# A change to a kernel

A Trainium2 kernel in raw Bass. Each change is traced through the code before it is run; then its result is given, and at the end why.

## The inputs

From the reference program:

~~~python
kernel_name = 'mk_xattn_ffn_d1_seqx_r8_88a702'
~~~

The reference program's inputs, by name, type and shape:

~~~text
x: float32 [1, 1024, 128]
ctx_1024: float32 [1, 6404, 128]
L0_xattn_Wq: float32 [128, 128]
L0_xattn_bq: float32 [128]
L0_xattn_Wk: float32 [128, 128]
L0_xattn_bk: float32 [128]
L0_xattn_Wv: float32 [128, 128]
L0_xattn_bv: float32 [128]
L0_xattn_Wo: float32 [128, 128]
L0_xattn_bo: float32 [128]
L0_ffn_ln1_w: float32 [128]
L0_ffn_ln1_b: float32 [128]
L0_ffn_ln2_w: float32 [128]
L0_ffn_ln2_b: float32 [128]
L0_ffn_Wqkv: float32 [128, 384]
L0_ffn_bqkv: float32 [384]
L0_ffn_Wo: float32 [128, 128]
L0_ffn_bo: float32 [128]
L0_ffn_gate_W: float32 [128, 8]
L0_ffn_fc1_w: float32 [8, 512, 128]
L0_ffn_fc1_b: float32 [8, 512]
L0_ffn_fc2_w: float32 [8, 128, 512]
L0_ffn_fc2_b: float32 [8, 128]
~~~

## The kernel

This version passes the check below. Parts that the changes do not touch are left out, as marked.

~~~python
from contextlib import ExitStack
import numpy as np
import concourse.bass as bass
from concourse import mybir
F32 = mybir.dt.float32
BF16 = mybir.dt.bfloat16
F32R = mybir.dt.float32r
U32 = mybir.dt.uint32
I32 = mybir.dt.int32
ALU = mybir.AluOpType
ACT = mybir.ActivationFunctionType
AX = mybir.AxisListType
P = 128
D = 128
H, HD = 16, 8
N = 1024
NB = N // P
SK = 6404
KT = SK // P
TAIL = SK - KT * P
HG = 4
NG = H // HG
QH = 512
NHALF = N // QH
UNITS = NG * NHALF
QB = QH // P
PAIRS = HG // 2
SPLIT = 2
TERMS = SPLIT * SPLIT * HD
MROWS = 3
ROWS = TERMS + MROWS
PARTS = 3
PROD = PARTS * PARTS * HD
ROWS1 = 96
ROWS2 = ROWS1 + PARTS
SKP = KT * P + 32
VC = HD + 1
STEP = 3
CW = 512
CHUNKS = -(-SK // CW)
KRING = 6
VG = -(-KT // 4)
E, F, FC = 8, 512, 4
SCALE = float(np.float32(1.0) / np.sqrt(np.float32(HD)))
EPS = 1e-5
TILES = HG * QB
SLOTS = 2
AHEAD = 2
SPU = 1 + HG * KT
APU = 1 + KT
LAG = 3
LAST = UNITS - 1
cwidth = lambda c: min(CW, SK - c * CW)
def order1():
    key_pieces = lambda c: [("kp", c, 0), ("kp", c, 1), ("k", c)]
    items = [("ln", 0), ("nx", 0)] + key_pieces(0) + [("xt", 0), ("kl", 0)] + key_pieces(1) + [("q", 0), ("ql", 0)]
    items += [("kl", 1)] + key_pieces(2) + [("kl", 2)] + key_pieces(3) + [("kl", 3)]
    halves = {(1, 6): ("ln", 1), (2, 4): ("nx", 1), (2, 7): ("xt", 1), (3, 1): ("q", 1), (3, 4): ("ql", 1)}
    slot = lambda u, i, x: [(w, u, i) + divmod(x, PAIRS) for w in ("hi", "lo")]
    for c in range(CHUNKS):
        tiles = min(4, KT - 4 * c)
# ... lines 62 to 71 left out
    items += [("parts", 0), ("vt", 0)]
    side = [(u, i, x) for u in range(1, UNITS) for i in range(CHUNKS) for x in range(QB * PAIRS)]
    held = []
    def take(weight):
        got = []
        while side and weight > 0:
            u, i, x = side.pop(0)
            got += slot(u, i, x)
            weight -= 1 if i < CHUNKS - 1 else 0.5
# ... lines 81 to 84 left out
            if (i, x) == (0, 2):
                held.append(("rows", u - 1))
        return got
    items += take(3) + [held.pop()] + take(2 * LAG - 3)
    for u in range(UNITS):
        for kt in range(KT):
            a, b = take(1), take(1)
            before = ("values",) + ((u, kt - 1) if kt else (u - 1, KT - 1))
            if u == LAST:
                early = EARLY_MAXIMA.get(kt, [])
                items += [("pair", u, kt, 0)] + early[:1] + [("pair", u, kt, 1)] + early[1:] + held
                items += [before + (x,) for x in ((2,) if kt else (0, 1))]
            else:
                items += [("score", u, kt, 0)] + a[:1] + [("score", u, kt, 1)] + a[1:]
                if kt or u:
                    items.append(before + (0,))
                items += [("score", u, kt, 2)] + b[:1] + [("score", u, kt, 3)] + b[1:] + held
                if kt or u:
                    items.append(before + (1,))
            held.clear()
            if u and kt == 0:
                items.append(("end", u - 1))
            if kt == 0:
                items.append(("tail", u))
            if u and kt == 1:
                held.append(("out", u - 1))
            if u == UNITS - 1 and kt in WAY_AT:
                items.append(("way", WAY_AT.index(kt)))
    return items + [("values", LAST, KT - 1, 2), ("end", LAST), ("out", LAST)]
WAY_AT = (3, 4, 11, 12)
EARLY_FROM = 20
def early_maxima():
    tiles = []
    for g in range(NG):
        slots = [("m0", g, (qb, t)) for qb in range(QB) for t in range(PAIRS)]
        tiles += [slots[0:2]] + [[x] for x in slots[2:]]
        tiles[-1].append(("m0parts", g))
        if g == 1:
            tiles.insert(len(tiles) - len(slots) + 2, [("m0rows", 0)])
    assert EARLY_FROM + len(tiles) <= KT
    return {EARLY_FROM + k: x for k, x in enumerate(tiles)}
EARLY_MAXIMA = early_maxima()
M0 = [x for kt in EARLY_MAXIMA for x in EARLY_MAXIMA[kt] if x[0] != "m0parts"]
M0_USE = {x: n for n, x in enumerate(M0)}
ITEMS1 = order1()
SLOTTED1 = [x for x in ITEMS1 if x[0] in ("hi", "rows", "out")]
USE1 = {x: n for n, x in enumerate(SLOTTED1)}
maxima_use = lambda u: USE1["rows", u]
output_use = lambda u: USE1["out", u]
PROJ = [({"kp": "k", "vp": "v"}.get(x[0], x[0]), x[1]) for x in ITEMS1
        if x[0] in ("vt", "nx", "xt") or x[0] in ("kp", "vp") and x[2] == 0]
PROJ_USE = {x: n for n, x in enumerate(PROJ)}
score_bank = lambda n: 4 + n % 3
PAIR_SLOTS = ((2, 4), (4, 6))
pair_slot = lambda kt, t: slice(*PAIR_SLOTS[(PAIRS * kt + t) % 2])
pair_exps = lambda p: SPU * LAST + 2 * (p + 1) + (p >= PAIRS)
TAIL_BANK = 6
EARLY = (6, 7, 4, 5, 6, 7)
proj_bank = lambda x: (EARLY + (6, 7))[min(PROJ_USE[x], len(EARLY) + PROJ_USE[x] % 2)]
USES0 = CHUNKS * QB * PAIRS
use_bank = lambda n: 2 * (n % 3 if n < USES0 else n % SLOTS)
def unit2(u):
    half, g = divmod(u, NG)
    return g, half
def kts2(half):
    return (half + 1) * QB
def slots2(half):
    return [(qb, t, c) for qb in range(QB) for t in range(PAIRS) for c in range(half + 1)]
def width2(half, qb, c):
    return ((qb + 1) * P, True) if c == half else (QH, False)
def cols2(half, kt):
    return max(0, kt - half * QB) * P
POST_PORTS = (0, 1, 3, 4, 6, 7)
WAY_PORTS = (0, 1, 4, 5, 6)
POST_AT = (1, 4, 7, 11, 14, 18, 23, 26)
def order2():
    HANDOVER = 200
    pe = lambda columns, passes=1: passes * columns / 1.8
    vector = lambda columns: 65 + columns / 0.96
    scalar = lambda columns: 50 + columns / 1.2
    side = [("rows", u, 0) for u in range(1, NG)]
    for u in range(NG, UNITS):
        side += [("max", u, x) for x in slots2(u // NG)]
        if u > NG:
            side.insert(len(side) - len(slots2(u // NG)) + AHEAD, ("rows", u - 1, 0))
    side.append(("rows", UNITS - 1, 0))
    main = [(w, u, x) for u in range(UNITS) for kt in range(kts2(u // NG) + 1)
            for w, x in ([("score", (kt, t)) for t in range(PAIRS)] if kt < kts2(u // NG) else [])
            + ([("values", kt - 1)] if kt else [])]
    way = [(0, 1800), (2500, 2000), (6000, 3500), (10500, 3500), (15500, 700), (18000, 1500), (20500, 2100)]
    staging = 16000
    items, now, dve, act = [], 0.0, 0.0, 0.0
    slot, scores = [0.0, 0.0], [0.0] * 3
    ready, exps, oa, outs = {("rows", 0): 0.0}, {}, {}, []
    ready.update({("parts", u): 0.0 for u in range(NG)})
    post = [(10000, 1500), (14000, 2000), (20000, 3500), (26000, 1500), (30000, 3000), (36000, 4500),
            (42000, 800), (46000, 800)]
    stage = post_stage = 0
    post_start = None
    while side or main:
        if post_start is not None and post_stage < len(post) and now >= post_start + post[post_stage][0]:
            items.append(("post", post_stage, 0))
            if post_stage in POST_PORTS:
                now = max(now, slot[0]) + 900
            dve = max(dve, now) + post[post_stage][1]
            if post_stage in POST_PORTS:
                slot = [slot[1], dve + HANDOVER]
            post_stage += 1
            continue
        if stage < len(way) and now >= way[stage][0]:
            items.append(("way", stage, 0))
            if stage in WAY_PORTS:
                now = max(now, slot[0]) + 900
            dve = max(dve, now) + way[stage][1]
            if stage in WAY_PORTS:
                slot = [slot[1], dve + HANDOVER]
            stage += 1
            continue
        starts = []
        free = slot[0]
        if outs and main[:1] != [] and oa[outs[0]] <= now or outs and not main:
            starts.append((max(now, free, oa[outs[0]]) - 1, 0, ("out", outs[0], 0)))
        if side and not (side[0][0] == "rows" and side[0][1] < NG and main and main[0][1] < side[0][1] - 1):
            w, u, t = side[0]
            after = ready["parts", u] if w == "rows" else 0.0
            if u == NG and w == "max" and t == (0, 0, 0):
                after = way[-1][0] + staging
            starts.append((max(now, free, after), 1, side[0]))
        if main:
            w, u, x = main[0]
            half = u // NG
            if w == "score" and ("rows", u) in ready:
                starts.append((max(now, scores[0], ready["rows", u]), 2, main[0]))
            if w == "values":
                starts.append((max(now, exps[u, x]), 2, main[0]))
        start, _, item = min(starts)
        items.append(item)
        w, u, x = item
        half = u // NG
        start = max(start, now)
        if w in ("max", "rows", "out"):
            if w == "max":
                w0, diagonal = width2(half, x[0], x[2])
                now = start + 60 + pe(w0)
                now += 300 * diagonal
                dve = max(dve, now + HANDOVER) + vector(2 * w0)
                if x == slots2(half)[-1]:
                    ready["parts", u] = dve + 1500
            if w == "rows":
                now = start + pe(QH, 2)
                dve = max(dve, now + HANDOVER) + vector(2 * QH)
                act = max(act, now + HANDOVER) + scalar(2 * QH)
                ready["rows", u] = max(act, dve) + HANDOVER
            if w == "out":
# ... lines 239 to 241 left out
                if u == NG - 1:
                    assert stage == len(way)
                    post_start = now
            slot = [slot[1], (max(dve, act) if w == "rows" else dve) + HANDOVER]
            if w != "out":
                side.pop(0)
        else:
            main.pop(0)
# ... lines 250 to 256 left out
            else:
                now = start + pe(columns, 4) + 60
                if x == kts2(half) - 1:
                    act = max(act, now + HANDOVER) + scalar(QH)
                    oa[u] = act + HANDOVER
                    outs.append(u)
    return items + [("out", u, 0) for u in outs]
ITEMS2 = order2()
SLOTTED2 = [x for x in ITEMS2 if x[0] in ("max", "rows", "out") or x[0] == "post" and x[1] in POST_PORTS
            or x[0] == "way" and x[1] in WAY_PORTS]
USE2 = {x: n for n, x in enumerate(SLOTTED2)}
def build(nc, A):
    ctx = ExitStack()
    with ctx:
        def sb(name, shape, dt=F32):
            return ctx.enter_context(nc.sbuf_tensor(name, shape, dt))
        def sem(name):
            return ctx.enter_context(nc.semaphore(name))
        ps = ctx.enter_context(nc.psum_tensor("ps", [P, 8, 512], F32))
        ACC = 7
        way0 = 2 * (output_use(UNITS - 2) % SLOTS)
        assert way0 == 0
        kparts = nc.dram_tensor("kparts", [SPLIT, P, SK], F32, kind="Internal").ap()
        qparts = nc.dram_tensor("qparts", [SPLIT, P, N], F32, kind="Internal").ap()
        k2parts = nc.dram_tensor("k2parts", [SPLIT, P, N], F32, kind="Internal").ap()
        q2parts = nc.dram_tensor("q2parts", [SPLIT, P, N], F32, kind="Internal").ap()
        def shared(*tensors):
            with ExitStack() as held:
                return [held.enter_context(nc.sbuf_tensor(*t)) for t in tensors]
        FLAT = 2 * PAIRS * SK * 2
# ... lines 287 to 302 left out
        TK = sb("TK", [P, NG, PAIRS, P], F32R)
        Vf = sb("Vf", [P, KT * H * VC + 32])
        V = Vf[:, 0:KT * H * VC].rearrange("p (t h c) -> p t h c", t=KT, h=H)
        V2 = V[:, 0:NB, :, :]
        VTAIL = sb("VTAIL", [P, NG, P])
        qf, q3 = shared(("qf", [P, N], F32), ("q3", [P, SPLIT, N], F32R))
        PR = sb("PR", [P, STEP, HG, QH])
        PRf = PR[:, :, :, :].rearrange("k a h q -> k (a h q)")
        PTAIL = sb("PTAIL", [P, QH])
        OA = sb("OA", [P, QH])
        OX = sb("OX", [P, NB, D])
        X = sb("X", [P, NB, D])
        Z = sb("Z", [P, NB, D])
        NX = sb("NX", [P, NB, D])
        XT = sb("XT", [P, N])
        PM = sb("PM", [P, HG, QB, CHUNKS])
# ... lines 319 to 324 left out
        RD = sb("RD", [P, QB, HG])
# ... lines 326 to 355 left out
        def split_place(half, k):
            base = w0 if half else 2 * H * QH
            a = base + 2 * k * (1 + SPLIT) * QH
            return (flat[:, a:a + 2 * QH].bitcast(F32),
                    flat[:, a + 2 * QH:a + 2 * (1 + SPLIT) * QH].bitcast(F32R).rearrange("p (j n) -> p j n", j=SPLIT))
        splits = [[split_place(half, k) for k in range(2)] for half in range(NHALF)]
        half_blocks = [slice(half * QB, (half + 1) * QB) for half in range(NHALF)]
        ctx_in = [sem(f"ctx_in{c}") for c in range(CHUNKS)]
        names = """x_in0 x_in1 wkv_in wq_in wv_in ident_in const_in late_in q3stored keys_in0 keys_in1 qu_in0 qu_in1 qu_in2 tk_in
            k_proj k_h k_l v_proj v_out ones_set key_ones q_zero ln_var ln_sqrt xn_ready xt_psum xt_ready q_proj q_f32 q_h
            q_l p1_ready p1_free max_parts shift_rows shift2_rows s_ready exp_done av_done acc_copied
            warm_set chain y_ready nx_ready nxt_psum nxt_ready v2_proj ot_psum ot_ready
            x_added qk_proj qk_f32 q2_h q2_l k2_h k2_l fixed2 m0_ready m0_free m0_parts causal v2_out q2stored k2stored q2_in0
            q2_in1 k2_in0 k2_in1 moe_in swapped_in n2_ready gate_d gate_e dg_ready post_psum post_read h_psum h_gelu
            g_psum h_gated h_used yt_copied yo_psum out_ready out_done""".split()
        S = {n: sem(n) for n in names}
# ... lines 372 to 385 left out
        for k in WAY_PORTS:
            n = BASE1 + USE2["way", k, 0]
            ways[1][k] = ((2 * (n % 2), 2 * (n % 2) + 1), S["p1_ready"], n + 1, S["p1_free"], n + 1)
        PORTS = [[], []]
# ... lines 390 to 394 left out
        def queries_out(eng, half):
            eng.wait_ge(S["q_l"], half + 1)
            q = slice(half * QH, (half + 1) * QH)
            eng.dma_start(qparts[:, :, q].rearrange("j p n -> p j n"), q3[:, :, q].bitcast(F32))\
               .then_inc(S["q3stored"], 16)
            eng.wait_ge(S["q3stored"], 16 * (half + 1))
        def queries_in(eng, u):
            g, half = divmod(u, NHALF)
            for i in range(SPLIT):
                src = qparts[i, g * HG * HD:(g + 1) * HG * HD, half * QH:(half + 1) * QH]\
                    .rearrange("(t r d) n -> r d t n", t=PAIRS, d=HD)
                for j in range(SPLIT):
                    for r in range(2):
                        row = 64 * r + (SPLIT * j + i) * HD
                        eng.dma_start(QU[row:row + HD, u % 3, :, :].bitcast(F32), src[r]).then_inc(qu_in[u % 3], 16)
# ... lines 410 to 412 left out
            def put(dst, src, s):
                sp.dma_start(dst, src).then_inc(s, 16)
# ... lines 415 to 428 left out
            def stage_keys(g, a, w, s):
                for j in range(SPLIT):
                    src = kparts[j, g * HG * HD:(g + 1) * HG * HD, a:a + w]\
                        .rearrange("(t r d) n -> r d t n", t=PAIRS, d=HD)
                    for i in range(SPLIT):
                        for r in range(2):
                            row = 64 * r + (SPLIT * j + i) * HD
                            put(keys[g % 2][row:row + HD, :, a:a + w].bitcast(F32), src[r], s)
            def stage_tail():
                for j in range(SPLIT):
                    src = kparts[j, :, KT * P:SK].rearrange("(g t r d) n -> t r d g n", g=NG, t=PAIRS, d=HD)
                    for i in range(SPLIT):
                        for h in range(HG):
                            t, r = divmod(h, 2)
                            row = 64 * r + (SPLIT * j + i) * HD
                            put(TK[row:row + HD, :, t, 32 * h:32 * h + TAIL].bitcast(F32), src[t, r], S["tk_in"])
            def store_keys(c):
                sp.wait_ge(S["k_l"], c + 1)
                a, w = c * CW, cwidth(c)
                put(kparts[:, :, a:a + w].rearrange("j p n -> p j n"), K3[:, c % KRING, :, 0:w].bitcast(F32), kstored[c % KRING])
            def first_stage(c):
                sp.wait_ge(kstored[c % KRING], 16 * (c // KRING + 1))
                stage_keys(0, c * CW, cwidth(c), first_keys[c])
# ... lines 452 to 508 left out
        def _(pool):
# ... lines 510 to 539 left out
            def fixed_rows(dst, value):
                for r in range(2):
                    for t in range(0, H // 2, 2):
                        pool.memset(dst[64 * r + TERMS:64 * r + 64, t:t + 2, :].bitcast(F32), value)\
                            .then_inc(S["fixed2"], 1)
            pool.wait_ge(S["av_done"], APU * (UNITS - 2))
            fixed_rows(Q20, 0.0)
# ... lines 547 to 551 left out
            fixed_rows(K21, 1.0)
            pool.wait_ge(S["fixed2"], 32)
            for what, u, x in ITEMS2:
                if what != "score" or x[1] != PAIRS - 1:
# ... lines 556 to 566 left out
        def _(act):
            def ln_sqrt(n, blocks=slice(0, NB)):
                act.wait_ge(S["ln_var"], n)
                act.activation(sd[:, blocks], ve[:, blocks], ACT.Sqrt).then_inc(S["ln_sqrt"], 1)
            def exp_tile(n, dst, src):
                act.wait_ge(S["s_ready"], n + 1)
                act.activation(dst, src, ACT.Exp).then_inc(S["exp_done"], 1)
# ... lines 574 to 640 left out
            def post(k, half):
                if k == 5:
                    act.wait_ge(S["gate_d"], half + 1)
                    act.activation(gts[:, 1, half_blocks[half]], gts[:, 0, half_blocks[half]], ACT.Exp)\
                       .then_inc(S["gate_e"], 1)
            for what, u, x in ITEMS2:
                if what == "way":
                    if u == 5:
                        for k, t in enumerate(("q2", "k2")):
# ... lines 650 to 689 left out
        def _(dve):
            chained = [0]
            maxima_out = [0]
            def link(ins):
                chained[0] += 1
                ins.then_inc(S["chain"], 1)
                dve.wait_ge(S["chain"], chained[0])
            variances = [0]
            def layernorm_statistics(src, blocks=slice(0, NB)):
                bs = range(blocks.start, blocks.stop)
                for b in bs:
                    i = dve.bn_stats(st[:, b, :], src[:, b, :])
                link(i)
                for b in bs:
                    i = dve.bn_aggr(mv[:, b, :], st[:, b, :])
                link(i)
                dve.tensor_scalar(ve[:, blocks], mv[:, blocks, 1], EPS, None, ALU.add).then_inc(S["ln_var"], 1)
                variances[0] += 1
                dve.wait_ge(S["ln_var"], variances[0])
            def refine(r, t, v):
                link(dve.tensor_tensor(t, r, r, ALU.mult))
                link(dve.tensor_tensor(t, t, v, ALU.mult))
                link(dve.tensor_scalar(t, t, -0.5, 1.5, ALU.mult, ALU.add))
                link(dve.tensor_tensor(r, r, t, ALU.mult))
            def layernorm_rows(src, dst, last, blocks=slice(0, NB), root=None):
                bs = range(blocks.start, blocks.stop)
                v, r, t = ve[:, blocks], rs[:, blocks], nt[:, blocks]
                if root is not None:
                    dve.wait_ge(S["ln_sqrt"], root)
                    link(dve.reciprocal(r, sd[:, blocks]))
                else:
                    link(dve.tensor_scalar(t.bitcast(I32), v.bitcast(I32), 1, None, ALU.logical_shift_right))
                    link(dve.tensor_scalar(r.bitcast(I32), t.bitcast(I32), -1.0, 1597463007.0, ALU.mult, ALU.add))
                    refine(r, t, v)
                    refine(r, t, v)
                refine(r, t, v)
                for b in bs:
                    i = dve.tensor_scalar(dst[:, b, :], src[:, b, :], mv[:, b, 0:1], rs[:, b:b + 1],
                                          ALU.subtract, ALU.mult)
                last(i)
            def over_rows(dst, in0, row, op, blocks=slice(0, NB)):
                n = blocks.stop - blocks.start
                return dve.tensor_tensor(dst[:, blocks, :], in0[:, blocks, :],
                                         row[:, None, :].to_broadcast([P, n, D]), op)
            def three_parts(dst):
                for part in range(PARTS - 1):
                    link(dve.tensor_copy(dst[:, :, :, part], C32[:, :, :]))
                    link(dve.tensor_tensor(C32[:, :, :], C32[:, :, :], dst[:, :, :, part], ALU.subtract))
                return dve.tensor_copy(dst[:, :, :, PARTS - 1], C32[:, :, :])
            def negated_maxima_parts(partial):
                link(dve.tensor_reduce(C32[:, :, :], partial, AX.X, ALU.max, negate=True))
                three_parts(C3).then_inc(S["max_parts"], 1)
                maxima_out[0] += 1
                dve.wait_ge(S["max_parts"], maxima_out[0])
            def normalise(g, half, bank, n):
                dve.wait_ge(S["p1_ready"], n)
                t = ps[:, bank, :].rearrange("p (b h c) -> p b h c", b=QB, c=32)
                link(dve.reciprocal(RD[:, :, :], t[:, :, :, HD]))
                o = OX[:, half * QB:(half + 1) * QB, g * HG * HD:(g + 1) * HG * HD]
                dve.tensor_tensor(o.rearrange("p b (h d) -> p b h d", d=HD), t[:, :, :, 0:HD],
                                  RD[:, :, :, None].to_broadcast([P, QB, HG, HD]), ALU.mult)\
                   .then_inc(S["p1_free"], 1)
            v2b = rows["bv2"][:, :].rearrange("p (h d) -> p h d", d=HD)
            def way(half):
                port = ways[half]
                n = output_use(UNITS - 2 + half)
                normalise(NG - 1, half, 2 * (n % 2), n + 1)
                dve.wait_ge(S["p1_free"], n + 1)
                blocks = half_blocks[half]
                columns = slice(half * QH, (half + 1) * QH)
                over_rows(OX, OX, rows["bv"], ALU.add, blocks).then_inc(S["nx_ready"], 1)
                over_rows(X, X, rows["bo"], ALU.add, blocks).then_inc(S["nx_ready"], 1)
                bank, ready, count, read, freed = port[0]
                dve.wait_ge(ready, count)
                dve.tensor_copy(XT[:, columns], ps[:, bank[0], :]).then_inc(read, 1)
                yield
                bank, ready, count, read, freed = port[1]
                dve.wait_ge(S["nx_ready"], 3 * half + 2)
                dve.wait_ge(ready, count)
                xs = X[:, blocks, :].rearrange("p b d -> p (b d)")
                dve.tensor_tensor(xs, xs, ps[:, bank[0], :], ALU.add).then_inc(read, 1)
                dve.wait_ge(read, freed)
                layernorm_statistics(X, blocks)
                yield
                layernorm_rows(X, Z, link, blocks)
                layernorm_statistics(Z, blocks)
                yield
                layernorm_rows(Z, NX, link, blocks)
                link(over_rows(NX, NX, rows["l1w"], ALU.mult, blocks))
                over_rows(NX, NX, rows["l1b"], ALU.add, blocks).then_inc(S["nx_ready"], 1)
                yield
                bank, ready, count, read, freed = port[4]
                dve.wait_ge(ready, count)
                dve.tensor_copy(XT[:, columns], ps[:, bank[0], :]).then_inc(read, 1)
                yield
                (fq, qparts2), (fk, kparts2) = splits[half]
                bank, ready, count, read, freed = port[5]
                dve.wait_ge(ready, count)
                dve.tensor_scalar(fq, ps[:, bank[0], :], cols[:, 2:3], SCALE, ALU.add, ALU.mult)
                dve.tensor_scalar(fk, ps[:, bank[1], :], cols[:, 3:4], None, ALU.add).then_inc(read, 1)
                if half == 0:
                    dve.wait_ge(read, freed)
                    for t, f, parts in (("q2", fq, qparts2), ("k2", fk, kparts2)):
                        dve.tensor_copy(parts[:, 0, :], f).then_inc(S[t + "_h"], 1)
                else:
                    yield
                for t, f, parts in (("q2", fq, qparts2), ("k2", fk, kparts2)):
                    dve.wait_ge(S[t + "_h"], half + 1)
                    dve.tensor_tensor(parts[:, 1, :], f, parts[:, 0, :].bitcast(F32), ALU.subtract).then_inc(S[t + "_l"], 1)
                bank, ready, count, read, freed = port[6]
                dve.wait_ge(ready, count)
                dve.wait_ge(S["av_done"], APU * (UNITS - 1) + (half + 1) * QB)
                dve.tensor_tensor(V2[:, blocks, :, 0:HD], ps[:, bank[0], :].rearrange("p (t h d) -> p t h d", t=QB, d=HD),
                                  v2b[:, None, :, :].to_broadcast([P, QB, H, HD]), ALU.add).then_inc(read, 1)
                yield
            second = way(1)
            dve.memset(exp_warm[:, :], 1.0).then_inc(S["warm_set"], 1)
            dve.wait_ge(S["wkv_in"], 32)
            for item in ITEMS1:
                what, u = item[:2]
                if what == "ln":
                    dve.wait_ge(x_in[u], 16)
                    layernorm_statistics(X, half_blocks[u])
                if what == "nx":
                    layernorm_rows(X, NX, lambda i: i.then_inc(S["xn_ready"], 1), half_blocks[u], u + 1)
                if what == "xt":
                    dve.wait_ge(S["xt_psum"], u + 1)
                    dve.tensor_copy(XT[:, u * QH:(u + 1) * QH], ps[:, proj_bank(("nx", u)), :]).then_inc(S["xt_ready"], 1)
                if what == "q":
                    q = slice(u * QH, (u + 1) * QH)
                    dve.wait_ge(S["q_proj"], u + 1)
                    dve.tensor_scalar(qf[:, q], ps[:, proj_bank(("xt", u)), :], cols[:, 0:1], SCALE,
                                      ALU.add, ALU.mult).then_inc(S["q_f32"], 1)
                if what == "ql":
# ... lines 824 to 870 left out
                if what == "out" and u == UNITS - 2:
                    dve.wait_ge(S["late_in"], 16 * 17)
                    for _ in way(0):
                        pass
            def post(half):
                ports = iter(PORTS[half])
                blocks = half_blocks[half]
                columns = slice(half * QH, (half + 1) * QH)
                def port():
                    bank, ready, n, read, count = next(ports)
                    dve.wait_ge(ready, n)
                    return bank, read, count
                link(over_rows(Z, Z, rows["bo2"], ALU.add, blocks))
                bank, read, _ = port()
                dve.tensor_copy(XT[:, columns], ps[:, bank, :]).then_inc(read, 1)
                yield
                bank, read, count = port()
                zs = Z[:, blocks, :].rearrange("p b d -> p (b d)")
                dve.tensor_tensor(zs, zs, ps[:, bank, :], ALU.add).then_inc(read, 1)
                dve.wait_ge(read, count)
                layernorm_statistics(Z, blocks)
                yield
                layernorm_rows(Z, NX, link, blocks)
                link(over_rows(NX, NX, rows["l2w"], ALU.mult, blocks))
                over_rows(NX, NX, rows["l2b"], ALU.add, blocks).then_inc(S["n2_ready"], 1)
                yield
                bank, read, _ = port()
                dve.tensor_copy(XT[:, columns], ps[:, bank, :]).then_inc(read, 1)
                link(dve.tensor_tensor(X[:, blocks, :], X[:, blocks, :], Z[:, blocks, :], ALU.add))
                yield
                bank, read, count = port()
                dve.tensor_copy(dgr[:, blocks, :], ps[:, bank, 0:QB * E].rearrange("p (b e) -> p b e", e=E))\
                   .then_inc(read, 1)
                dve.wait_ge(read, count)
                bs = range(blocks.start, blocks.stop)
                for b in bs:
                    i = dve.max(top[:, b, :], dgr[:, b, :])
                link(i)
                for b in bs:
                    i = dve.max_index(topi[:, b, :], top[:, b, :], dgr[:, b, :])
                link(i)
                dve.tensor_tensor(gts[:, 0, blocks], top[:, blocks, 1], top[:, blocks, 0], ALU.subtract)\
                   .then_inc(S["gate_d"], 1)
                link(dve.tensor_copy(topf[:, blocks, :], topi[:, blocks, 0:2]))
                yield
                dve.wait_ge(S["gate_e"], half + 1)
                link(dve.tensor_scalar(gts[:, 2, blocks], gts[:, 1, blocks], 1.0, None, ALU.add))
                link(dve.reciprocal(gts[:, 2, blocks], gts[:, 2, blocks]))
                link(dve.tensor_tensor(gts[:, 3, blocks], gts[:, 1, blocks], gts[:, 2, blocks], ALU.mult))
                for r in range(2):
                    for b in bs:
                        i = dve.tensor_scalar(dg[:, r, b, :], iota[:, :], topf[:, b, r:r + 1],
                                              gts[:, 2 + r, b:b + 1], ALU.is_equal, ALU.mult)
                link(i)
                link(dve.tensor_tensor(dg[:, 0, blocks, :], dg[:, 0, blocks, :], dg[:, 1, blocks, :], ALU.add))
                link(dve.tensor_copy(dg3[:, blocks, 0, :], dg[:, 0, blocks, :]))
                link(dve.tensor_tensor(dgr[:, blocks, :], dg[:, 0, blocks, :], dg3[:, blocks, 0, :], ALU.subtract))
                link(dve.tensor_copy(dg3[:, blocks, 1, :], dgr[:, blocks, :]))
                dve.tensor_tensor(dg3[:, blocks, 2, :], dgr[:, blocks, :], dg3[:, blocks, 1, :], ALU.subtract)\
                   .then_inc(S["dg_ready"], 1)
                yield
                bank, read, _ = port()
                dve.tensor_copy(gT[:, columns], ps[0:E, bank, :]).then_inc(read, 1)
                yield
                bank, read, _ = port()
                dve.tensor_copy(gT3[:, columns], ps[0:PARTS * E, bank, 0:QH // 2].bitcast(BF16)).then_inc(read, 1)
                yield
            post0, post1 = post(0), post(1)
            for what, u, t in ITEMS2:
                if what == "way":
                    next(second)
                if what == "post":
                    next(post0)
                if what not in ("max", "rows", "out"):
                    continue
                g, half = unit2(u)
                n = BASE1 + USE2[what, u, t]
                bank = 2 * (n % 2)
                if what == "max":
                    qb, pair, c = t
                    w, _ = width2(half, qb, c)
                    dve.wait_ge(S["p1_ready"], n + 1)
                    dve.tensor_reduce(PM2[:, 2 * pair:2 * pair + 2, qb, c], ps[:, bank:bank + 2, 0:w], AX.X, ALU.max)\
                       .then_inc(S["p1_free"], 1)
                    if t == slots2(half)[-1]:
                        dve.wait_ge(S["p1_free"], n + 1)
                        negated_maxima_parts(PM2[:, :, :, :])
                if what == "rows":
                    dve.wait_ge(S["p1_ready"], n + 1)
                    dve.tensor_copy(q2s[half][64 + TERMS:64 + ROWS, PAIRS * g:PAIRS * (g + 1), :],
                                    ps[64 + TERMS:64 + ROWS, bank:bank + 2, :]).then_inc(S["p1_free"], 1)
                if what == "out":
                    normalise(g, half, bank, n + 1)
            for m in range(NHALF * E * FC):
                if m in POST_AT:
                    next(post1)
                dve.wait_ge(S["h_gelu"], m + 1)
                dve.wait_ge(S["g_psum"], m // FC + 1)
                if m >= 4:
                    dve.wait_ge(S["h_used"], m - 3)
                dve.tensor_tensor(PRf[:, (4 + m % 4) * QH:(5 + m % 4) * QH],
                                  PRf[:, (m % 4) * QH:(m % 4 + 1) * QH],
                                  ps[:, 4 + (m // FC) % 2, :], ALU.mult).then_inc(S["h_gated"], 1)
            for half in range(NHALF):
                dve.wait_ge(S["yo_psum"], half + 1)
                xs = X[:, half * QB:(half + 1) * QB, :].rearrange("p b d -> p (b d)")
                os = NX[:, half * QB:(half + 1) * QB, :].rearrange("p b d -> p (b d)")
                dve.tensor_tensor(os, xs, ps[:, half, :], ALU.add).then_inc(S["out_ready"], 1)
        @block.tensor
        def _(pe):
            def proj_free(item):
                n = PROJ_USE[item]
                back = 4 if n < len(EARLY) else 2
                if n < back:
                    return
                what, u = PROJ[n - back]
                s, count = {"k": ("k_l", u + 1), "v": ("v_out", u + 1), "vt": ("v_out", VG + HG),
                            "nx": ("xt_ready", u + 1), "xt": ("q_f32", u + 1)}[what]
                pe.wait_ge(S[s], count)
            def fill(n):
                back = 3 if n < USES0 else SLOTS
                if n >= back:
                    pe.wait_ge(S["p1_free"], n - back + 1)
                    if n - SLOTS < BASE1 and SLOTTED1[n - SLOTS][0] == "rows":
                        pe.wait_ge(S["shift_rows"], SLOTTED1[n - SLOTS][1] + 1)
            def max_half(u, n, i, qb, t, r):
                g = u // NHALF
                row = slice(64 * r, 64 * r + 64)
                return pe.matmul(ps[:, use_bank(n) + r, 0:cwidth(i)], QU[row, u % 3, t, qb * P:(qb + 1) * P],
                                 keys[g % 2][row, t, i * CW:i * CW + cwidth(i)], start=True, stop=True,
                                 tile_position=(64 * r, 0))
            def score_tile(u, kt, h):
                n = SPU * u + (h if kt == 0 else 1 + HG * kt + h)
                if n >= 3:
                    pe.wait_ge(S["exp_done"], n - 2)
                t, r = divmod(h, 2)
                row = slice(64 * r, 64 * r + 64)
                pe.matmul(ps[:, score_bank(n), :], keys[(u // NHALF) % 2][row, t, kt * P:(kt + 1) * P],
                          QU[row, u % 3, t, :], start=True, stop=True, tile_position=(64 * r, 0))\
                  .then_inc(S["s_ready"], 1)
            def score_pair(u, kt, t):
                p = PAIRS * kt + t
                if p == 1:
                    pe.wait_ge(S["exp_done"], SPU * u)
                if p >= 2:
                    pe.wait_ge(S["exp_done"], pair_exps(p - 2))
                for r in range(2):
                    row = slice(64 * r, 64 * r + 64)
                    pe.matmul(ps[:, pair_slot(kt, t).start + r, :], keys[(u // NHALF) % 2][row, t, kt * P:(kt + 1) * P],
                              QU[row, u % 3, t, :], start=True, stop=True, tile_position=(64 * r, 0))\
                      .then_inc(S["s_ready"], 1)
            def tail_tile(u):
                n = SPU * u + HG
                pe.wait_ge(S["exp_done"], SPU * u if u == LAST else n - 2)
                for t in range(PAIRS):
                    i = pe.matmul(ps[:, TAIL_BANK if u == LAST else score_bank(n), :], TK[:, u // NHALF, t, :], QU[:, u % 3, t, :],
                                  start=(t == 0), stop=(t == PAIRS - 1))
                i.then_inc(S["s_ready"], 1)
# ... lines 1029 to 1041 left out
            def pair_rows(bank, parts):
                for h in range(HG):
                    t, r = divmod(h, 2)
                    for b in range(QB):
                        i = pe.matmul(ps[64 * r + TERMS:64 * r + ROWS, bank + t, b * P:(b + 1) * P],
                                      parts[:, h, b, :], identb[:, :], start=True, stop=True,
                                      tile_position=(0, 64 * r + TERMS))
                return i
            def output_blocks(n, bank, copies):
                pe.wait_ge(S["acc_copied"], copies)
                fill(n)
                for b in range(QB):
                    i = pe.transpose(ps[:, bank, b * P:(b + 1) * P], OA[:, b * P:(b + 1) * P], ident[:, :])
                i.then_inc(S["p1_ready"], 1)
            def mask_pair(bank, w):
                for part in range(2):
                    for r in (1, 0):
                        row = slice(64 * r, 64 * r + 64)
                        eye, mask = (identb, maskq) if part == 0 else (swapped[:, 0, :], swapped[:, 1, :])
                        i = pe.matmul(ps[:, bank + r, w - P:w], eye[row, :], mask[row, :], start=False, stop=True,
                                      skip_group_check=True, tile_position=(64 * r, 0))
                return i
            def transpose_output(half):
                if half == 0:
                    pe.wait_ge(S["late_in"], 16 * 17)
                pe.wait_ge(S["nx_ready"], 3 * half + 1)
                bank, ready = ways[half][0][:2]
                for b in range(QB):
                    i = pe.transpose(ps[:, bank[0], b * P:(b + 1) * P], OX[:, half * QB + b, :], ident[:, :])
                i.then_inc(ready, 1)
            def project_output(half):
                pe.wait_ge(*ways[half][0][3:])
                bank, ready = ways[half][1][:2]
                for b in range(QB):
                    t = half * QB + b
                    i = pe.matmul(ps[:, bank[0], b * D:(b + 1) * D], XT[:, t * P:(t + 1) * P], wo[:, :],
                                  start=True, stop=True)
                i.then_inc(ready, 1)
            def transpose_normalised(half):
                pe.wait_ge(S["nx_ready"], 3 * half + 3)
                bank, ready = ways[half][4][:2]
                for b in range(QB):
                    i = pe.transpose(ps[:, bank[0], b * P:(b + 1) * P], NX[:, half * QB + b, :], ident[:, :])
                i.then_inc(ready, 1)
            def project_queries_keys(half):
                pe.wait_ge(*ways[half][4][3:])
                columns = slice(half * QH, (half + 1) * QH)
                bank, ready = ways[half][5][:2]
                pe.matmul(ps[:, bank[0], :], wqkv[:, 0:D], XT[:, columns], start=True, stop=True)
                pe.matmul(ps[:, bank[1], :], wqkv[:, D:2 * D], XT[:, columns], start=True, stop=True).then_inc(ready, 1)
            def project_values(half):
                bank, ready = ways[half][6][:2]
                for b in range(QB):
                    t = half * QB + b
                    i = pe.matmul(ps[:, bank[0], b * D:(b + 1) * D], XT[:, t * P:(t + 1) * P], wqkv[:, 2 * D:3 * D],
                                  start=True, stop=True)
                i.then_inc(ready, 1)
            ON_THE_WAY = (transpose_output, project_output, transpose_normalised, project_queries_keys, project_values)
            pe.wait_ge(S["wkv_in"], 32)
            for item in ITEMS1:
# ... lines 1102 to 1172 left out
                if what == "m0":
                    qb, t = item[2]
                    n = M0_USE[item]
                    if n == 0:
                        for k in ("q2_in0", "k2_in0"):
                            pe.wait_ge(S[k], 16 * 8)
                        pe.wait_ge(S["fixed2"], 16)
                        pe.wait_ge(S["swapped_in"], 16 * 4)
                        pe.wait_ge(*ways[0][5][3:])
# ... lines 1182 to 1209 left out
                        pe.wait_ge(S["tk_in"], 16 * 16)
                    tail_tile(u)
                if what == "values":
                    values(u, *item[2:])
                if what == "end":
                    pe.matmul(ps[:, ACC, :], VTAIL[:, u // NHALF, :], PTAIL[:, :], start=False, stop=True,
                              skip_group_check=True).then_inc(S["av_done"], 1)
                if what == "out":
                    n = USE1[item]
                    output_blocks(n, 2 * (n % 2), u + 1)
                if what == "way":
                    ON_THE_WAY[u](0)
                    if u == 3:
                        project_values(0)
            def post(p, half):
                bank, ready = PORTS[half][p][:2]
                if p == 0:
                    pe.wait_ge(S["p1_free"], BASE1 + USE2["out", NG * (half + 1) - 1, 0] + 1)
                else:
                    pe.wait_ge(PORTS[half][p - 1][3], PORTS[half][p - 1][4])
                if p == 2:
                    pe.wait_ge(S["n2_ready"], half + 1)
                if p == 4:
                    pe.wait_ge(S["dg_ready"], half + 1)
                for b in range(QB):
                    t = half * QB + b
                    rows128, xt = slice(b * P, (b + 1) * P), XT[:, t * P:(t + 1) * P]
                    if p == 0:
                        i = pe.transpose(ps[:, bank, rows128], OX[:, t, :], ident[:, :])
                    if p == 1:
                        i = pe.matmul(ps[:, bank, rows128], xt, wo2[:, :], start=True, stop=True)
                    if p == 2:
                        i = pe.transpose(ps[:, bank, rows128], NX[:, t, :], ident[:, :])
                    if p == 3:
                        i = pe.matmul(ps[:, bank, b * E:(b + 1) * E], xt, gw[:, :], start=True, stop=True)
                    if p == 4:
                        i = pe.transpose(ps[0:E, bank, rows128], dg[:, 0, t, :], ident[:, :])
                    if p == 5:
                        i = pe.transpose(ps[0:PARTS * E, bank, b * P // 2:(b + 1) * P // 2].bitcast(BF16),
                                         dg3[:, t, :, :].rearrange("p j e -> p (j e)"), identb[:, :])
                i.then_inc(ready, 1)
            def slot_free(what, u, x):
                n = USE2[what, u, x]
                fill(BASE1 + n)
                if n >= 2 and SLOTTED2[n - 2][0] == "rows":
                    pe.wait_ge(S["shift2_rows"], SLOTTED2[n - 2][1] + 1)
            pe.wait_ge(S["m0_free"], len(M0))
            for what, u, x in ITEMS2:
                if what == "way":
                    if u in WAY_PORTS:
                        slot_free(what, u, x)
                        ON_THE_WAY[WAY_PORTS.index(u)](1)
                    continue
                if what == "post":
                    if u in POST_PORTS:
                        slot_free(what, u, x)
                        post(POST_PORTS.index(u), 0)
                    continue
                g, half = unit2(u)
                if (what, u, x) == ("max", NG, (0, 0, 0)):
                    pe.wait_ge(*ways[1][6][3:])
                    for t in ("q2_in1", "k2_in1"):
                        pe.wait_ge(S[t], 16 * 8)
                    pe.wait_ge(S["fixed2"], 32)
                if (what, u, x) in USE2:
                    n = BASE1 + USE2[what, u, x]
                    bank = 2 * (n % 2)
                    if n - BASE1 >= 2 and SLOTTED2[n - BASE1 - 2][0] == "rows":
                        pe.wait_ge(S["shift2_rows"], SLOTTED2[n - BASE1 - 2][1] + 1)
                if what == "max":
                    qb, t, c = x
                    w, diagonal = width2(half, qb, c)
                    fill(n)
                    for r in (1, 0):
                        row = slice(64 * r, 64 * r + 64)
                        i = pe.matmul(ps[:, bank + r, 0:w], q2s[half][row, PAIRS * g + t, qb * P:(qb + 1) * P],
                                      k2s[c][row, PAIRS * g + t, 0:w], start=True, stop=True,
                                      tile_position=(64 * r, 0))
                    if diagonal:
                        i = mask_pair(bank, w)
                    i.then_inc(S["p1_ready"], 1)
                if what == "rows":
                    if u < NG:
                        pe.wait_ge(S["m0_parts"], u + 1)
                    else:
                        pe.wait_ge(S["max_parts"], UNITS + u - NG + 1)
                    fill(n)
                    pair_rows(bank, C30[:, u] if u < NG else C3).then_inc(S["p1_ready"], 1)
                if what == "out":
                    output_blocks(n, bank, UNITS + u + 1)
                if what == "score":
                    kt, t = x
                    c0 = cols2(half, kt)
                    if kt == 0 and t == 0:
                        pe.wait_ge(S["shift2_rows"], u + 1)
                        if u:
                            pe.wait_ge(S["p1_free"], BASE1 + USE2["rows", u, 0] + 1)
                    k0 = kt % QB * P
                    for r in range(2):
                        n = SBASE2[u] + HG * kt + 2 * t + r
                        pe.wait_ge(S["exp_done"], n - 2)
                        row = slice(64 * r, 64 * r + 64)
                        pe.matmul(ps[:, score_bank(n), c0:QH], k2s[kt // QB][row, PAIRS * g + t, k0:k0 + P],
                                  q2s[half][row, PAIRS * g + t, c0:QH], start=True, stop=True, tile_position=(64 * r, 0))\
                          .then_inc(S["s_ready"], 1)
                if what == "values":
                    a = ABASE2[u] + x
                    c0 = cols2(half, x)
                    pe.wait_ge(S["exp_done"], SBASE2[u] + HG * (x + 1))
                    if x >= half * QB:
                        pe.wait_ge(S["causal"], QB * u + x - half * QB + 1)
                    if x == 0:
                        pe.wait_ge(S["acc_copied"], UNITS + u)
                    for h in range(HG):
                        v0 = (x * H + g * HG + h) * VC
                        i = pe.matmul(ps[32 * h:32 * h + 32, ACC, c0:QH], Vf[:, v0:v0 + 32],
                                      PR[:, a % STEP, h, c0:QH], start=(x == 0), stop=(x == kts2(half) - 1),
                                      skip_group_check=True, tile_position=(0, 32 * h))
                    i.then_inc(S["av_done"], 1)
            def up(m):
                half, e, c = m // (E * FC), (m // FC) % E, m % FC
                if m >= 4:
                    pe.wait_ge(S["h_gelu"], m - 3)
                pe.matmul(ps[:, m % 4, :], fc1[:, e, c * P:(c + 1) * P], XT[:, half * QH:(half + 1) * QH],
                          start=True, stop=True).then_inc(S["h_psum"], 1)
            def gate(k):
                half, e = divmod(k, E)
                if e == 0:
                    pe.wait_ge(*PORTS[half][-1][3:])
                if k >= 2:
                    pe.wait_ge(S["h_gated"], FC * (k - 1))
                pe.matmul(ps[:, 4 + k % 2, :], sel[:, e, :], gT3[:, half * QH:(half + 1) * QH],
                          start=True, stop=True).then_inc(S["g_psum"], 1)
# ... lines 1343 to 1347 left out
            MM = NHALF * E * FC
# ... lines 1349 to 1371 left out
def kernel(**inputs):
# ... lines 1373 to 1376 left out
    bf = ml_dtypes.bfloat16
    f = lambda n: a["L0_ffn_" + n]
    xa = lambda n: a["L0_xattn_" + n]
    col = lambda v: v.reshape(D, 1)
    row = lambda v: v.reshape(1, D)
    padrows = np.zeros((ROWS2 - PROD, SKP), bf)
    padrows[ROWS1 - PROD:, :SK] = 1
# ... lines 1384 to 1388 left out
    arrays = {
# ... lines 1390 to 1400 left out
        "iota": np.tile(np.arange(E, dtype=np.float32), (P, 1)), "sel": sel,
# ... lines 1402 to 1405 left out
    dram = {n: nc.dram_tensor("in_" + n, v.shape, mybir.dt.from_np(v.dtype), kind="ExternalInput").ap()
            for n, v in arrays.items()}
    dram["out"] = nc.dram_tensor("out", (1, N, D), F32, kind="ExternalOutput").ap()
    build(nc, dram)
    r = run_bass_kernel_spmd(nc, [{"in_" + n: v for n, v in arrays.items()}], core_ids=[0])
    return r.results[0]["out"]
~~~

## The check

Each version is built for the chip and then run in the instruction-level simulator with its race detector on. The run must end, and the outputs must be finite and agree with the reference within bounds. A version can fail by a data race, a semaphore race, a deadlock, NaN or inf, wrong values, a read of memory that it has not written, or a refusal by the build. The simulator fills memory that was never written with NaN and refuses most reads of bytes that still belong to an earlier tile.

## Change 1, to the kernel above

~~~diff
--- before.py
+++ after.py
@@ -150,6 +150,8 @@
     return (half + 1) * QB
 def slots2(half):
     return [(qb, t, c) for qb in range(QB) for t in range(PAIRS) for c in range(half + 1)]
+def own_keys_last(slots):
+    return sorted(slots, key=lambda x: x[2])
 def width2(half, qb, c):
     return ((qb + 1) * P, True) if c == half else (QH, False)
 def cols2(half, kt):
@@ -164,15 +166,15 @@
     scalar = lambda columns: 50 + columns / 1.2
     side = [("rows", u, 0) for u in range(1, NG)]
     for u in range(NG, UNITS):
-        side += [("max", u, x) for x in slots2(u // NG)]
+        side += [("max", u, x) for x in (own_keys_last(slots2(1)) if u == NG else slots2(1))]
         if u > NG:
             side.insert(len(side) - len(slots2(u // NG)) + AHEAD, ("rows", u - 1, 0))
     side.append(("rows", UNITS - 1, 0))
     main = [(w, u, x) for u in range(UNITS) for kt in range(kts2(u // NG) + 1)
             for w, x in ([("score", (kt, t)) for t in range(PAIRS)] if kt < kts2(u // NG) else [])
             + ([("values", kt - 1)] if kt else [])]
-    way = [(0, 1800), (2500, 2000), (6000, 3500), (10500, 3500), (15500, 700), (18000, 1500), (20500, 2100)]
-    staging = 16000
+    way = [(1500, 1400), (3300, 2900), (5500, 5400), (10800, 5200), (16900, 700), (18400, 1500), (20000, 2100)]
+    staging = 11500
     items, now, dve, act = [], 0.0, 0.0, 0.0
     slot, scores = [0.0, 0.0], [0.0] * 3
     ready, exps, oa, outs = {("rows", 0): 0.0}, {}, {}, []
@@ -1268,8 +1270,10 @@
                 g, half = unit2(u)
                 if (what, u, x) == ("max", NG, (0, 0, 0)):
                     pe.wait_ge(*ways[1][6][3:])
-                    for t in ("q2_in1", "k2_in1"):
-                        pe.wait_ge(S[t], 16 * 8)
+                    pe.wait_ge(S["q2_in1"], 16 * 8)
+                    pe.wait_ge(S["fixed2"], 24)
+                if (what, u, x) == ("max", NG, (0, 0, 1)):
+                    pe.wait_ge(S["k2_in1"], 16 * 8)
                     pe.wait_ge(S["fixed2"], 32)
                 if (what, u, x) in USE2:
                     n = BASE1 + USE2[what, u, x]
~~~

### Trace

1. The diff, in order.
   - `own_keys_last` is new: a sort of (qb, t, c) tuples by c.
   - In `order2`, `side` lists unit NG=4 in the sorted order. Units 5 to 7 use `slots2(1)`, and u // NG is 1 for all four.
   - The `way` start times and DVE costs change, and `staging` goes from 16000 to 11500. These feed ITEMS2, USE2, the slot numbers n, and the PSUM bank pairs 0-1 and 2-3.
   - On the tensor queue, the first maximum of unit 4 now waits for `q2_in1` at 128 and `fixed2` at 24. The waits for `k2_in1` at 128 and `fixed2` at 32 move to item (0,0,1).

2. Does the sort keep the items the code names specially? `slots2(1)` runs (0,0,0),(0,0,1),(0,1,0),...,(3,1,1), 16 entries. The stable sort gives eight with c=0, from (0,0,0) to (3,1,0), then eight with c=1, from (0,0,1) to (3,1,1). The first is still (0,0,0), where the initial waits stand. The last is still (3,1,1), so `if t == slots2(half)[-1]` on the vector queue and `if x == slots2(half)[-1]` in the planner both fire after all 16. (0,0,1) is the first with c=1, so the moved waits precede every c=1 item. A trigger in mid-list would have lost maxima, but none lands there.

3. Do the partial maxima land in the right place? The write is `PM2[:, 2 * pair:2 * pair + 2, qb, c]`, indexed by item and not by position. All 16 (qb, pair, c) cells are written before `negated_maxima_parts(PM2...)`, which waits p1_free at n+1 first. The width comes from c: c=0 gives 512 without a mask, c=1 gives 128, 256, 384, 512 with `mask_pair`, which adds onto the bank just written by start=True. The order of c has no effect.

4. What does a c=0 item of unit 4 read? `q2s[half][row, ...]` with half=1 is Q21, and `k2s[c]` with c=0 is K20. K20's staged rows were awaited at the first m0 item: `for k in ("q2_in0", "k2_in0")` at 16*8, with `fixed2` at 16. Q21's staged rows are covered by `q2_in1` at 128, the same total as before. K21 is first read by c=1, behind `k2_in1` at 128.

5. Does `fixed2` at 24 cover Q21's fixed rows? `fixed_rows` makes 2 * 4 = 8 memsets, each +1. Four calls make the 32 that the pool itself waits for. The printed calls are Q20 first and K21 last. Lines 547 to 551 are left out. The first-half consumer reads Q20 and K20 after 16, so K20 belongs to the second group; Q21 is then the third, counts 17 to 24, and K21 is 25 to 32. The Trainium skill's PSUM page states that the GpSimd queue is strict FIFO. Its GPSIMD page warns that an instruction completes only when all eight cores are done and that cores may run ahead into the next one. The increment is still per completed memset, and all come from one queue, so K21's increments are not an alternative way to 24. The same form of wait already stands at 16.

6. Can the tensor engine read while K21 is being filled? The pool memsets and the key staging write K21; the c=0 matmuls read Q21 and K20. These are separate named operands in `q2s` and `k2s`. The unit-4 scores that read `k2s[1]` follow shift2_rows for unit 4, which follows its rows item and all its maxima. The tensor queue has then passed the second wait.

7. Can the row shift overwrite Q21 under the maxima? Rows for unit 4 write group 0 only, after max_parts for unit 4. Rows 4 is inserted two slots into unit 5, whose maxima read group 1. Units 5 to 7 keep their order.

8. Do slot banks still hand over? n comes from USE2 over the new list, and bank is 2*(n%2). `fill(n)` waits p1_free at n-1 (back=2), so the pair's previous reader is done. After a rows item, `SLOTTED2[n - 2][0] == "rows"` adds the shift2_rows wait. Way and post items use `slot_free` with the same two tests. `ways[1][k]` is derived from USE2 too, so counts, banks and order move together.

9. Do way stages match their generator? `second = way(1)` yields after ports 0 and 1, after Z's statistics, after NX, after ports 4 and 5 (the half-1 branch), and after port 6: seven yields for seven `way` entries. `stage` rises by one, so the order is kept for any times. WAY_PORTS holds 0, 1, 4, 5, 6, matching the five tensor functions.

10. Could unit 4's first maximum precede way stage 6 and hang? Its planned time is 20000 + 11500 = 31500, formerly 36500. Half-0 exponentials take about 8 * 633 = 5.1 µs a unit on average, so near 20 µs for four, plus three rows copies of 0.9 µs: about 23 µs. `out` 3 carries `assert stage == len(way)`, and the last threshold fell from 20500 to 20000 while DVE costs rose from 15100 to 19200, both in the assert's favour. The intervening planner lines are partly left out, so this is an estimate. The maximum at 31500 comes after.

11. Are all eight post stages still emitted? The last threshold is post_start + 46000, near 70 µs. Sixteen maxima after 31.5 µs add about 15 µs, and four half-1 units of about 12 µs each carry the list to roughly 95 µs. The stages fit, so gT3 is produced before `gate(0)`.

12. Does the later k2 wait form a cycle? The tensor queue stops at (0,0,1) until key staging ends. That needs `k2_l`, produced by the vector engine at way stage 6, and K21's memsets, issued before the pool's ITEMS2 loop. Neither printed producer needs a maximum of unit 4. The staging queue's own position is in left-out lines; the printed code shows no dependence on c=0 items.

13. Weighing: reordering, counts and bank reuse follow from one shared list. The riskiest new access is the c=0 matmul reading Q21 before K21 is ready; `pe.wait_ge(S["q2_in1"], 16 * 8)` with `pe.wait_ge(S["fixed2"], 24)` closes it, given the order derived in step 5. What remains is that left-out order and the planner assertion. The forecast is a pass.

Verdict before the run: it passes the check (chance of passing: 87 in 100).

### Result

The version failed with a data race.

~~~text
RaceCondition: Single-core race (core 0)
READ(OX) without proper synchronization with prior op WRITE(OX) which is DVE instruction #1087, but this READ is only synchronized with DVE instructions through #1086.
Prior Instruction I-6963 : DVE TensorTensor wait:S[chain]>=117 out=[dt.float32@OX_set+608:[[1024, 128], [128, 4], [1, 32]]] in=[dt.float32@ps_set+1024:[[4096, 128], [32, 16], [1, 8]], dt.float32@RD_set:[[16, 128], [1, 16], [0, 8]]] op=AluOpType.mult  update:S[p1_free]++1
Current Instruction I-6965 : DVE TensorTensor wait:S[p1_free]>=848 out=[dt.float32@OX_set+512:[[1024, 128], [1, 512]]] in=[dt.float32@OX_set+512:[[1024, 128], [1, 512]], dt.float32@r_bv_set:[[128, 128], [0, 4], [1, 128]]] op=AluOpType.add  update:S[nx_ready]++1
~~~

## Trying a fix

The message puts the write of `OX` at DVE instruction #1087, I-6963, while I-6965 waits `p1_free` at 848 and is ordered only through #1086. Both are in `way(1)`: `normalise`, then the `bv` add. Its count n + 1 belongs to the last output of ITEMS1, whose `normalise` runs only inside way stage 0. With the first threshold 0, that stage led ITEMS2. At 1500 it does not: at now = 0 `("rows", 1, 0)` is eligible and wins, so its vector copy raises `p1_free` first and supplies the 848. `normalise` then makes 849. `fill` in the tensor queue trusts the same order, so its bank hand-over slips too. The repair tried here runs this `normalise` before any ITEMS2 increment. Raising one wait would still leave `p1_free` out of slot order for `fill`. A yield after it, with one `next(second)` before the loop, mends both whatever the planned times.

~~~diff
--- before.py
+++ after.py
@@ -758,4 +758,5 @@
                 normalise(NG - 1, half, 2 * (n % 2), n + 1)
                 dve.wait_ge(S["p1_free"], n + 1)
+                yield
                 blocks = half_blocks[half]
                 columns = slice(half * QH, (half + 1) * QH)
@@ -939,4 +940,5 @@
                 yield
             post0, post1 = post(0), post(1)
+            next(second)
             for what, u, t in ITEMS2:
                 if what == "way":
~~~

The last output is now normalised before every ITEMS2 slot, so `p1_free` rises in slot order and both the 848 wait and `fill` mean what they count. `way(1)` has eight yields for one early call and seven stages; `way(0)` is drained by its loop. The early wait needs only the tensor queue's last ITEMS1 output, so no cycle appears. The remaining risk is the left-out `fixed2` order and other users of the new planned order; a pass is likely. Chance of passing: 85 in 100.

The patched version passed the check.

The run confirms that an early `normalise` of the last output removes the race; the patched version was not run on a chip. The patch cures the fault: the count once more stands for its own slot, for `way(1)` and for `fill`. It gives up doing the rows 1 copy before that `normalise`, an order the shared count cannot carry. Both additions keep their place in stage 0. The two hunks work as a pair, and no run tested either alone. The definition of `BASE1` and the vector queue's handling of the other ITEMS1 outputs are in left-out lines; that ITEMS2 slots begin at n = 848, and that no other line normalises the last output, is inferred from the printed uses and the message.

## Why change 1 failed

The deciding rule is that a cumulative count stands for one producer only if the wait cannot be met without that producer's increment. It comes from the code and the message: `n + 1` in `way(1)` names a phase-1 slot, while its `normalise` ran wherever the planner put stage 0. Before the change, the first entry (0, 1800) in `way` protected these lines, because the planner emits a due stage before it compares any other item.

The Trainium skill's VectorE page says that DRAIN does not make a same-engine read after write safe. Whether this 512-element add, reading from its start, would catch stale elements is not run.

The trace in hindsight. Step 9 went wrong. It counted seven yields for seven stages and concluded "so the order is kept for any times". It never looked at what lies before the first yield: `normalise(NG - 1, half, 2 * (n % 2), n + 1)` and its wait on a fixed phase-1 count. Only the order among way stages was kept, not their order against rows items. Running `order2` for its first trip, with `now` 0 and threshold 1500, would have shown it.

Step 8 is also false where it says that `fill(n)` means "the pair's previous reader is done". For n = 849 the wait is for 848, which the rows copy meets while `normalise` may still have bank 2 to read. If that slot is way 0, its transposes are held by `nx_ready` instead. Step 13 repeats the error in "reordering, counts and bank reuse follow from one shared list": the wait in `way(1)` takes its count from `output_use`, which is built from ITEMS1, so it does not move with ITEMS2. The steps on Q21, K21 and the sorted maxima are not contradicted by the runs; the patched version keeps those parts of the change and passes.

To carry over. When planner times move a generator stage, list what it executes, the code before its first yield included, and check that each fixed-count wait there still needs its own producer once other increments of the same semaphore can come first.
